# A change to a kernel

A Trainium2 kernel in raw Bass. Each change is traced through the code before it is run; then its result is given, and at the end why.

## The kernel

This version passes the check below.

~~~python
from contextlib import ExitStack
import concourse.bass as bass
from concourse import mybir
ALU = mybir.AluOpType
ACT = mybir.ActivationFunctionType
AX_X = mybir.AxisListType.X
F32 = mybir.dt.float32
I32 = mybir.dt.int32
U32 = mybir.dt.uint32
P = 128
BANK = 512
GF = 8
GS = GF // 2
T_RING = 3
SHARED_RING = 4
TURNED_RING = 6
BURST = 2
SUM_LAG = 5
LAST_SUM_LAG = 2
QUAD = 32
ORDER = ("first second",
         "turned0 cross0 turned0 cross0 first second",
         "turned0 cross1 turned1 cross0 turned0 cross1 cross1 cross0 first second",
         "cross0 turned1 cross2 turned0 cross1 turned2 cross0 turned1 turned2 cross0 turned1 turned2 first second")
PAUSE_AFTER = 4
EVAC_LEAD_0 = 2
EVAC_LEAD = 1
DVE_SHARE = {16: 7, 12: 5}
LAST_SHARE = {30: 9, 31: 11}
K_LEAD = 3
TR_STEP = (-4, -2, 4, 15)
Z_STEP = 6
MLP_STEP = {("l1", 0): (1, 11), ("l1", 1): (1, 17), ("l1", 2): (1, 21), ("l1", 3): (2, 2),
            ("l2", 0): (2, 11), ("l2", 1): (2, 18), ("l3", 0): (2, 23)}
LAST_STEP = {("l1", 0): (1, 10), ("l1", 1): (1, 13), ("l1", 2): (1, 16), ("l1", 3): (1, 18),
             ("l2", 0): (1, 21), ("l2", 1): (1, 23), ("l3", 0): (1, 26)}
def plan(fields):
    slots = []
    for h in range(fields // GF):
        f = [GF * h + x for x in range(GF)]
        n = 0
        for word in ORDER[h].split():
            if word[:-1] in ("cross", "turned"):
                kind, g, a = word[:-1], int(word[-1]), n // h
                new, old = f[2 * a:2 * a + 2], [GF * g + x for x in range(GF)]
                n += 1
                if kind == "cross":
                    slots.append(((kind, g, h, a), [[(new[x], j) for j in old] for x in (0, 1)]))
                else:
                    slots.append(((kind, g, h, a), [[(i, j) for i in old[x::2] for j in new] for x in (0, 1)]))
            elif word == "first":
                slots.append(((word, h, h, GS - 1),
                              [[(f[x], j) for j in f[2:8]] + [(f[4 + x], j) for j in f[6:8]] for x in (0, 1)]))
            else:
                slots.append(((word, h, h, GS - 1),
                              [[(f[2], j) for j in f[4:8]] + [(f[0], f[1]), (f[4], f[5])],
                               [(f[3], j) for j in f[4:8]] + [(f[3], f[2]), (f[7], f[6])]]))
    return slots
def runs(pairs):
    out = []
    for m, (i, _) in enumerate(pairs):
        if out and out[-1][0] == i:
            out[-1][2] += 1
        else:
            out.append([i, m, 1])
    return out
def z_columns(slots, dense):
    turned = [s for s, ((kind, *_), _) in enumerate(slots) if kind == "turned"]
    rest = QUAD - 2 * len(turned)
    pieces = [2 * P + QUAD * q + 2 * len(turned) + x for q in range(2 * P // QUAD) for x in range(rest)]
    dense_at, pieces = pieces[:dense], pieces[dense:]
    at, columns = 0, []
    for s, ((kind, *_), halves) in enumerate(slots):
        n = len(halves[0]) + len(halves[1])
        if kind == "turned":
            k = turned.index(s)
            columns.append([2 * P + q % 2 * P + q // 2 * QUAD + 2 * k + j for q in range(n // 2) for j in (0, 1)])
        elif n == 2 * GF and len(pieces) >= n:
            columns.append(pieces[:n])
            pieces = pieces[n:]
        else:
            columns.append(list(range(at, at + n)))
            at += n
    assert at == 2 * P and not pieces
    return columns, dense_at
def dlrm_tower(nc, dense, ids, tables, W1, b1, W2, b2, W3, KT, out):
    B, DC = dense.shape
    NF = len(tables)
    D = tables[0].shape[1]
    H1, H2 = W2.shape
    TILES = B // P
    NP = NF * (NF - 1) // 2
    GROUPS = NF // GF
    KC = W1.shape[0] // P
    M1, M2 = H1 // P, H2 // P
    SLOTS = plan(NF)
    NS = len(SLOTS)
    SIZE = [len(halves[0]) + len(halves[1]) for _, halves in SLOTS]
    K_AT = [sum(SIZE[:s]) for s in range(NS)]
    UPRIGHT = [s for s in range(NS) if SLOTS[s][0][0] != "turned"]
    TURNED = [s for s in range(NS) if SLOTS[s][0][0] == "turned"]
    Z_COLUMNS, DENSE_AT = z_columns(SLOTS, DC)
    ZB = KC - 2
    assert sum(SIZE) == NP and NP + DC == KC * P and KC == 4 and 2 * D == P and TILES % 2 == 0
    assert sorted(sum(Z_COLUMNS, DENSE_AT)) == list(range(KC * P))
    REST = QUAD - 2 * len(TURNED)
    assert len(TURNED) % BURST == 0 and DC % REST == 0
    MIXED = [n for n, s in enumerate(UPRIGHT) if Z_COLUMNS[s][0] >= ZB * P]
    LAST_MIXED = max(MIXED, default=-1)
    FIRST_BLOCK = 1 + max(n for n, s in enumerate(UPRIGHT) if Z_COLUMNS[s][0] < P)
    STEPS = TILES * NS
    first_right = [min(s for s, (k, _) in enumerate(SLOTS) if k[2] == g) for g in range(GROUPS)]
    first_own = [min(s for s, (k, _) in enumerate(SLOTS) if k[1] == k[2] == g) for g in range(GROUPS)]
    pairs = [{(min(x), max(x)) for half in halves for x in half} for _, halves in SLOTS]
    assert len(set().union(*pairs)) == NP
    last_right = [max(s for s, (k, _) in enumerate(SLOTS) if k[2] == g) for g in range(GROUPS)]
    MLPS = [(0,)] + [(2 * x - 1, 2 * x) for x in range(1, TILES // 2)] + [(TILES - 1,)]
    MLP_OF = {t: x for x, tiles in enumerate(MLPS) for t in tiles}
    upright_at = {(t, s): len(UPRIGHT) * t + n for t in range(TILES) for n, s in enumerate(UPRIGHT)}
    turned_at = {(t, s): len(TURNED) * t + n for t in range(TILES) for n, s in enumerate(TURNED)}
    bursts = len(TURNED) // BURST
    burst_at = {NS * t + TURNED[BURST * n + BURST - 1] + (LAST_SUM_LAG if t == TILES - 1 else SUM_LAG): (t, n)
                for t in range(TILES) for n in range(bursts)}
    assert len(burst_at) == TILES * bursts
    evac_at = {NS * t + TURNED[-1] + SUM_LAG: t for t in range(TILES - 1)}
    STACKS = GROUPS * GS
    UNITS = [[range(0, GS), *(range(x, x + 1) for x in range(GS, STACKS))]]
    UNITS += [[range(GS * g, GS * g + GS) for g in range(GROUPS)]] * (TILES - 1)
    def unit_of(t, stack):
        return next(n for n, unit in enumerate(UNITS[t]) if stack in unit)
    uses = []
    for n, unit in enumerate(UNITS[0]):
        g, a = unit[0] // GS, unit[0] % GS
        uses.append((first_right[g] + g * a - 1, "tr", 0, n))
    for t in range(1, TILES):
        for g in range(GROUPS):
            uses.append((NS * t + TR_STEP[g], "tr", t, g))
    for t in range(TILES - 1):
        uses.append((NS * (t + 1) + Z_STEP, "z", t, 0))
    for x, tiles in enumerate(MLPS[:-1]):
        for (what, m), at in (LAST_STEP if tiles[-1] == TILES - 2 else MLP_STEP).items():
            uses.append((NS * (tiles[-1] + at[0]) + at[1], what, x, m))
    uses.sort(key=lambda x: x[0])
    ordinal = {use[1:]: n for n, use in enumerate(uses)}
    for x, tiles in enumerate(MLPS[:-1]):
        order = [ordinal["z", t, 0] for t in tiles] + [ordinal["l1", x, m] for m in range(M1)]
        order += [ordinal["l2", x, m] for m in range(M2)] + [ordinal["l3", x, 0]]
        assert order == sorted(order) and (x == 0 or ordinal["l2", x - 1, M2 - 1] < ordinal["l1", x, 0])
    uses_at = {}
    for n, (at, *use) in enumerate(uses):
        uses_at.setdefault(at, []).append((n, *use))
    ctx = ExitStack()
    with ctx:
        def sb(name, shape, dt):
            return ctx.enter_context(nc.sbuf_tensor(name, shape, dt))
        def sem(name):
            return ctx.enter_context(nc.semaphore(name))
        kst = sb("kst", [P, NP * D // 2], F32)
        E = sb("E", [P, 2, NF, D], F32)
        eT = sb("eT", [P, 2, NF // 2, P], F32)
        prod = sb("prod", [P, SHARED_RING, 2 * BANK], F32)
        prod_t = sb("prod_t", [P, TURNED_RING, 2 * BANK], F32)
        z = sb("z", [P, 2, KC * P], F32)
        zT = sb("zT", [P, 2, KC, 2 * P], F32)
        h1T = sb("h1T", [P, M1, 2 * P], F32)
        h2T = sb("h2T", [P, M2, 2 * P], F32)
        w1 = sb("w1", [P, KC, H1], F32)
        w2 = sb("w2", [P, M1, H2], F32)
        w3 = sb("w3", [P, M2], F32)
        b1c = sb("b1c", [P, M1], F32)
        b2c = sb("b2c", [P, M2], F32)
        ident = sb("ident", [P, P], F32)
        ones = sb("ones", [P, 2 * QUAD - 2], F32)
        idx = sb("idx", [P, TILES, NF], I32)
        y = sb("y", [1, B], F32)
        pause = sb("pause", [P, BANK], F32)
        T = ctx.enter_context(nc.psum_tensor("T", [P, T_RING, 2 * BANK], F32))
        psE = ctx.enter_context(nc.psum_tensor("psE", [P, BANK], F32))
        psZ = ctx.enter_context(nc.psum_tensor("psZ", [P, BANK], F32))
        idx_first = sem("idx_first")
        idx_rest = sem("idx_rest")
        gathered_0 = [sem(f"gathered_0_{x}") for x in range(STACKS)]
        gathered = [[sem(f"gathered{u}_{g}") for g in range(GROUPS)] for u in range(2)]
        dense_in = [sem(f"dense_in{u}") for u in range(2)]
        weights_in = sem("weights_in")
        k_in = [sem(f"k_in{s}") for s in range(NS)]
        ident_0 = sem("ident_0")
        ident_1 = sem("ident_1")
        z_zero = sem("z_zero")
        ones_0 = sem("ones_0")
        ones_1 = sem("ones_1")
        paused = sem("paused")
        bank_full = sem("bank_full")
        bank_free = sem("bank_free")
        t_ready = sem("t_ready")
        mult_done = sem("mult_done")
        dve_reduced = sem("dve_reduced")
        act_reduced = sem("act_reduced")
        summed = sem("summed")
        z_block_out = sem("z_block_out")
        tail_pe = sem("tail_pe")
        tail_act = sem("tail_act")
        tail_dve = sem("tail_dve")
        y_out = sem("y_out")
        def share(t, s):
            return LAST_SHARE.get(s, DVE_SHARE[SIZE[s]]) if t == TILES - 1 else DVE_SHARE[SIZE[s]]
        ends = [T[:, (STEPS - 3 + x) % T_RING, BANK * y:BANK * y + P] for x in range(3) for y in (0, 1)]
        Z_OUT, L1_OUT = (ends[0], ends[4]), (psE[:, 0:P], ends[1], ends[2], ends[3])
        L2_OUT, L3_OUT = (ends[5], psZ[:, 0:P]), ends[0]
        LAST_ZT = (len(MLPS) - 1) % 2
        def k_cols(s):
            return slice(K_AT[s] * D // 2, (K_AT[s] + SIZE[s]) * D // 2)
        def place(t, s):
            return prod[:, upright_at[t, s] % SHARED_RING, :]
        def place_turned(t, s):
            return prod_t[:, turned_at[t, s] % TURNED_RING, :]
        def s_ring(t, s):
            return (NS * t + s) % T_RING
        block = ctx.enter_context(nc.Block())
        @block.sync
        def _(sp):
            def load_k(s):
                sp.dma_start(kst[:, k_cols(s)], KT[:, k_cols(s)]).then_inc(k_in[s], 16)
            def load_dense(t):
                to = z[:, t % 2, ZB * P:ZB * P + DC // REST * QUAD].rearrange("p (q c) -> p q c", c=QUAD)[:, :, QUAD - REST:QUAD]
                sp.dma_start(to, dense[bass.ts(t, P), :].rearrange("p (q c) -> p q c", c=REST)).then_inc(dense_in[t % 2], 16)
            def store_y(x):
                start, size = MLPS[x][0] * P, len(MLPS[x]) * P
                sp.dma_start(out[:, start:start + size], y[:, start:start + size]).then_inc(y_out, 16)
            sp.dma_start(idx[:, 0, :], ids[0:P, :]).then_inc(idx_first, 16)
            for s in range(NS):
                stack = GS * SLOTS[s][0][2] + SLOTS[s][0][3] - K_LEAD
                if SLOTS[s][0][2] > 0 and (stack < 0 or SLOTS[s][0][2:] != SLOTS[s - 1][0][2:]):
                    sp.wait_ge(gathered_0[max(0, stack)], 16 * 2)
                load_k(s)
                if s == first_own[1]:
                    sp.dma_start(idx[:, 1:TILES, :], ids[P:B, :].rearrange("(t p) f -> p t f", p=P)).then_inc(idx_rest, 16)
            sp.wait_ge(z_zero, 1)
            load_dense(0)
            load_dense(1)
            sp.wait_ge(gathered_0[STACKS - 1], 16 * 2)
            sp.dma_start(w1[:, :, :], W1.rearrange("(k p) m -> p k m", p=P)).then_inc(weights_in, 16)
            sp.dma_start(w2[:, :, :], W2.rearrange("(k p) m -> p k m", p=P)).then_inc(weights_in, 16)
            sp.dma_start(w3[:, :], W3).then_inc(weights_in, 16)
            sp.dma_start(b1c[:, :], b1).then_inc(weights_in, 16)
            sp.dma_start(b2c[:, :], b2).then_inc(weights_in, 16)
            for t in range(TILES):
                if t >= 1 and t + 1 < TILES:
                    sp.wait_ge(summed, bursts * t)
                    load_dense(t + 1)
                for x, tiles in enumerate(MLPS[:-1]):
                    if ordinal["l3", x, 0] < ordinal.get(("z", t, 0), len(uses)) and (
                            t == 0 or ordinal["l3", x, 0] >= ordinal["z", t - 1, 0]):
                        sp.wait_ge(bank_free, ordinal["l3", x, 0] + 1)
                        store_y(x)
            sp.wait_ge(tail_act, 6)
            store_y(len(MLPS) - 1)
            sp.wait_ge(y_out, 16 * len(MLPS))
        @block.gpsimd
        def _(pool):
            def gather(t, f):
                u, g = t % 2, f // GF
                if t == 0 and f == 0:
                    pool.wait_ge(idx_first, 16)
                if t == 1 and f == 0:
                    pool.wait_ge(idx_rest, 16)
                if t >= 1 and NS * (t - 1) + f > 0:
                    pool.wait_ge(mult_done, NS * (t - 1) + f)
                nc.gpsimd.indirect_dma_start(
                    out=E[:, u, f, :], out_offset=None, in_=tables[f],
                    in_offset=bass.IndirectOffsetOnAxis(ap=idx[:, t, f:f + 1].bitcast(U32), axis=0),
                ).then_inc(gathered[u][g] if t else gathered_0[f // 2], 16)
            def keep_apart(n):
                if n > 0:
                    pool.wait_ge(paused, n)
                nc.gpsimd.memset(pause[:, :], 0.0).then_inc(paused, 1)
            nc.gpsimd.memset(ident[:, :], 0.0).then_inc(ident_0, 1)
            nc.gpsimd.memset(z[:, :, ZB * P:KC * P], 0.0).then_inc(z_zero, 1)
            for f in range(GF):
                gather(0, f)
                if f % PAUSE_AFTER == PAUSE_AFTER - 1:
                    keep_apart(f // PAUSE_AFTER)
            pool.wait_ge(ident_0, 1)
            nc.gpsimd.affine_select(out=ident[:, :], in_=ident[:, :], compare_op=ALU.not_equal, fill=1.0,
                                    base=0, pattern=[[-1, P]], channel_multiplier=1).then_inc(ident_1, 1)
            for f in range(GF, NF):
                gather(0, f)
                if f % PAUSE_AFTER == PAUSE_AFTER - 1:
                    keep_apart(f // PAUSE_AFTER)
            for t in range(1, TILES):
                for f in range(NF):
                    gather(t, f)
        @block.scalar
        def _(act):
            def evacuate(n, what, x, m):
                act.wait_ge(bank_full, n + 1)
                if what == "tr":
                    unit = UNITS[x][m]
                    last = nc.scalar.activation(eT[:, x % 2, unit[0]:unit[-1] + 1, :],
                                                psE[:, 0:len(unit) * P].rearrange("p (a b) -> p a b", b=P), ACT.Copy)
                elif what == "z":
                    at = MLPS[MLP_OF[x]].index(x) * P
                    last = nc.scalar.activation(zT[:, MLP_OF[x] % 2, 0:ZB, at:at + P], psE[:, 0:ZB * P].rearrange("p (k b) -> p k b", b=P), ACT.Copy)
                else:
                    size = len(MLPS[x]) * P
                    if what == "l1":
                        last = nc.scalar.activation(h1T[:, m, 0:size], psE[:, 0:size], ACT.Relu, bias=b1c[:, m:m + 1])
                    elif what == "l2":
                        last = nc.scalar.activation(h2T[:, m, 0:size], psE[:, 0:size], ACT.Relu, bias=b2c[:, m:m + 1])
                    else:
                        last = nc.scalar.activation(y[:, MLPS[x][0] * P:MLPS[x][0] * P + size], psE[0:1, 0:size], ACT.Copy)
                last.then_inc(bank_free, 1)
            def evacuate_block(t):
                at = MLPS[MLP_OF[t]].index(t) * P
                act.wait_ge(summed, bursts * (t + 1))
                nc.scalar.activation(zT[:, MLP_OF[t] % 2, ZB:KC, at:at + P], psZ[:, 0:2 * P].rearrange("p (k b) -> p k b", b=P), ACT.Copy).then_inc(z_block_out, 1)
            def reduce(t, s):
                act.wait_ge(mult_done, NS * t + s + 1)
                if t == 0 and s == UPRIGHT[0]:
                    act.wait_ge(z_zero, 1)
                if s == UPRIGHT[0] and t >= 2:
                    act.wait_ge(bank_full, ordinal["z", t - 2, 0] + 1)
                    act.wait_ge(summed, bursts * (t - 1))
                for m in range(share(t, s), SIZE[s]):
                    x = place(t, s)[:, m * D:(m + 1) * D]
                    last = nc.scalar.activation(x, x, ACT.Copy, accum_out=z[:, t % 2, Z_COLUMNS[s][m]:Z_COLUMNS[s][m] + 1])
                last.then_inc(act_reduced, 1)
            evacs_at = {}
            for at, some in uses_at.items():
                lead = EVAC_LEAD_0 if at < NS else EVAC_LEAD
                evacs_at.setdefault(max(-1, at - lead), []).extend(some)
            first_layer = True
            for n, *use in evacs_at.get(-1, []):
                evacuate(n, *use)
            for t in range(TILES):
                for s in range(NS):
                    if NS * t + s in evac_at:
                        evacuate_block(evac_at[NS * t + s])
                    for n, what, x, m in evacs_at.get(NS * t + s, []):
                        if what == "l1" and first_layer:
                            act.wait_ge(weights_in, 5 * 16)
                            first_layer = False
                        evacuate(n, what, x, m)
                    if (t, s) in upright_at:
                        reduce(t, s)
                    if (t, s) == (TILES - 1, NS - 3):
                        act.wait_ge(tail_pe, 1)
                        nc.scalar.activation(zT[:, LAST_ZT, 0, 0:P], Z_OUT[0], ACT.Copy).then_inc(tail_act, 1)
                        evacuate_block(TILES - 1)
            act.wait_ge(tail_pe, 2)
            nc.scalar.activation(zT[:, LAST_ZT, 1, 0:P], Z_OUT[1], ACT.Copy).then_inc(tail_act, 1)
            for m in (0, 2):
                act.wait_ge(tail_pe, 3 + m)
                nc.scalar.activation(h1T[:, m, 0:P], L1_OUT[m], ACT.Relu, bias=b1c[:, m:m + 1]).then_inc(tail_act, 1)
            act.wait_ge(tail_pe, 3 + M1)
            nc.scalar.activation(h2T[:, 0, 0:P], L2_OUT[0], ACT.Relu, bias=b2c[:, 0:1]).then_inc(tail_act, 1)
            act.wait_ge(tail_pe, 3 + M1 + M2)
            nc.scalar.activation(y[:, B - P:B], L3_OUT[0:1], ACT.Copy).then_inc(tail_act, 1)
        @block.vector
        def _(dve):
            def multiply(t, s):
                (kind, g, h, a), _ = SLOTS[s]
                u = t % 2
                dve.wait_ge(t_ready, NS * t + s + 1)
                if kind == "turned":
                    if t == 0 or s == first_right[h] or SLOTS[s - 1][0][0] != "turned":
                        dve.wait_ge(bank_free, ordinal["tr", t, unit_of(t, GS * h + a)] + 1)
                    n = turned_at[t, s] - TURNED_RING
                    if n >= 0:
                        dve.wait_ge(summed, n // BURST + 1)
                    j = (GF * h) // 2 + a
                    nc.vector.tensor_tensor(place_turned(t, s).rearrange("p (q b) -> p q b", b=P),
                                            T[:, s_ring(t, s), :].rearrange("p (q b) -> p q b", b=P),
                                            eT[:, u, j:j + 1, :].broadcast_to([P, 2 * GS, P]), ALU.mult).then_inc(mult_done, 1)
                    return
                if s == first_own[h]:
                    if t == 0:
                        for x in range(GS * h, GS * h + GS):
                            dve.wait_ge(gathered_0[x], 16 * 2)
                    else:
                        dve.wait_ge(gathered[u][h], 16 * GF * ((t + 1) // 2))
                before = upright_at[t, s] - SHARED_RING + 1
                if before > 0:
                    dve.wait_ge(act_reduced, before)
                    dve.wait_ge(dve_reduced, before)
                p = place(t, s)[:, 0:SIZE[s] * D].rearrange("p (x m h) -> p x m h", x=2, h=D)
                ts = T[:, s_ring(t, s), :].rearrange("p (x m h) -> p x m h", x=2, h=D)
                right = E[:, u, GF * g:GF * g + GF, :]
                def twice(a, c):
                    return right[:, a:c, :].unsqueeze(1).broadcast_to([P, 2, c - a, D])
                if kind == "cross":
                    last = nc.vector.tensor_tensor(p, ts, twice(0, GF), ALU.mult)
                elif kind == "first":
                    nc.vector.tensor_tensor(p[:, :, 0:6, :], ts[:, :, 0:6, :], twice(2, 8), ALU.mult)
                    last = nc.vector.tensor_tensor(p[:, :, 6:8, :], ts[:, :, 6:8, :], twice(6, 8), ALU.mult)
                else:
                    nc.vector.tensor_tensor(p[:, :, 0:4, :], ts[:, :, 0:4, :], twice(4, 8), ALU.mult)
                    last = nc.vector.tensor_tensor(p[:, :, 4:6, :], ts[:, :, 4:6, :],
                                                   right.rearrange("p (k f) h -> p f k h", k=2)[:, 1:3, :, :], ALU.mult)
                last.then_inc(mult_done, 1)
            def reduce(t, s):
                k, at = share(t, s), Z_COLUMNS[s][0]
                assert Z_COLUMNS[s][:k] == list(range(at, at + k))
                dve.wait_ge(mult_done, NS * t + s + 1)
                nc.vector.tensor_reduce(z[:, t % 2, at:at + k], place(t, s)[:, 0:k * D].rearrange("p (n h) -> p n h", h=D),
                                        AX_X, ALU.add).then_inc(dve_reduced, 1)
            nc.vector.memset(ones[:, :], 0.0).then_inc(ones_0, 1)
            dve.wait_ge(ones_0, 1)
            for x in (0, 1):
                nc.vector.memset(ones[x * D:x * D + D, QUAD - 2 + x:QUAD - 1 + x], 1.0).then_inc(ones_1, 1)
            for at in range(STEPS + 1):
                t, s = at // NS, at % NS
                if at < STEPS:
                    multiply(t, s)
                    if t == 0 and s == UPRIGHT[0]:
                        dve.wait_ge(z_zero, 1)
                    if s == UPRIGHT[0] and t >= 2:
                        dve.wait_ge(bank_full, ordinal["z", t - 2, 0] + 1)
                        dve.wait_ge(summed, bursts * (t - 1))
                if at >= 1 and ((at - 1) // NS, (at - 1) % NS) in upright_at:
                    reduce((at - 1) // NS, (at - 1) % NS)
            def relu(o, x, bias):
                nc.vector.tensor_scalar(o, x, bias, 0.0, ALU.add, ALU.max).then_inc(tail_dve, 1)
            for m in (1, 3):
                dve.wait_ge(tail_pe, 3 + m)
                relu(h1T[:, m, 0:P], L1_OUT[m], b1c[:, m:m + 1])
            dve.wait_ge(tail_pe, 4 + M1)
            relu(h2T[:, 1, 0:P], L2_OUT[1], b2c[:, 1:2])
        @block.tensor
        def _(pe):
            def transpose_unit(t, n):
                unit = UNITS[t][n]
                if t > 0:
                    pe.wait_ge(gathered[t % 2][n], 16 * GF * ((t + 1) // 2))
                for at, x in enumerate(unit):
                    f = 2 * x
                    if t == 0:
                        pe.wait_ge(gathered_0[x], 16 * 2)
                    last = nc.tensor.transpose(psE[:, at * P:(at + 1) * P], E[:, t % 2, f:f + 2, :].rearrange("p f h -> p (f h)"), ident[:, :])
                last.then_inc(bank_full, 1)
            def transpose_z(t):
                pe.wait_ge(dve_reduced, len(UPRIGHT) * (t + 1))
                pe.wait_ge(act_reduced, len(UPRIGHT) * (t + 1))
                for k in range(ZB):
                    last = nc.tensor.transpose(psE[:, k * P:(k + 1) * P], z[:, t % 2, k * P:(k + 1) * P], ident[:, :])
                return last
            def layer(o, w, src, blocks, part):
                for k in range(blocks)[part]:
                    last = nc.tensor.matmul(o, w(k), src[:, k, :], start=(k == 0), stop=(k == blocks - 1))
                return last
            def dense_layer(what, x, m, size, o, part=slice(None)):
                if what == "l1":
                    return layer(o, lambda k: w1[:, k, m * P:(m + 1) * P], zT[:, x % 2, :, 0:size], KC, part)
                if what == "l2":
                    return layer(o, lambda k: w2[:, k, m * P:(m + 1) * P], h1T[:, :, 0:size], M1, part)
                return layer(o[0:1], lambda k: w3[:, k:k + 1], h2T[:, :, 0:size], M2, part)
            def wait_inputs(what, x, m):
                if what == "l1" and m == 0:
                    if x == 0:
                        pe.wait_ge(weights_in, 5 * 16)
                    pe.wait_ge(z_block_out, MLPS[x][-1] + 1)
            def use_bank(n, what, x, m):
                if n > 0:
                    pe.wait_ge(bank_free, n)
                if what == "tr":
                    transpose_unit(x, m)
                elif what == "z":
                    transpose_z(x).then_inc(bank_full, 1)
                else:
                    wait_inputs(what, x, m)
                    size = len(MLPS[x]) * P
                    dense_layer(what, x, m, size, psE[:, 0:size]).then_inc(bank_full, 1)
            def products(t, s):
                (kind, g, h, a), halves = SLOTS[s]
                if t == 0:
                    pe.wait_ge(k_in[s], 16)
                if t == 0 or s == first_right[h]:
                    pe.wait_ge(bank_free, ordinal["tr", t, unit_of(t, GS * h + a)] + 1)
                if NS * t + s >= T_RING:
                    pe.wait_ge(mult_done, NS * t + s - T_RING + 1)
                at = K_AT[s] * D // 2
                if kind == "turned":
                    for m in range(GS):
                        for x in (0, 1):
                            rows = slice(x * D, x * D + D)
                            last = nc.tensor.matmul(T[:, s_ring(t, s), x * BANK + m * P:x * BANK + (m + 1) * P],
                                                    kst[rows, at + m * P:at + (m + 1) * P], eT[rows, t % 2, GS * g + m, :],
                                                    start=True, stop=True)
                    last.then_inc(t_ready, 1)
                    return
                parts = [runs(half) for half in halves]
                order = [(x, *part) for both in zip(*parts) for x, part in enumerate(both)]
                order += [(x, *part) for x in (0, 1) for part in parts[x][min(map(len, parts)):]]
                for x, i, m, w in order:
                    rows = slice(x * D, x * D + D)
                    assert i % 2 == x
                    last = nc.tensor.matmul(T[:, s_ring(t, s), x * BANK + m * D:x * BANK + (m + w) * D],
                                            eT[rows, t % 2, i // 2, :], kst[rows, at + m * D:at + (m + w) * D], start=True, stop=True)
                last.then_inc(t_ready, 1)
            def sum_burst(t, n):
                pe.wait_ge(mult_done, NS * t + TURNED[BURST * n + BURST - 1] + 1)
                if n == 0 and t == 0:
                    pe.wait_ge(ones_1, 2)
                if n == 0 and t > 0:
                    pe.wait_ge(z_block_out, t)
                if n == 0:
                    pe.wait_ge(dve_reduced, len(UPRIGHT) * t + LAST_MIXED + 1)
                    pe.wait_ge(act_reduced, len(UPRIGHT) * t + LAST_MIXED + 1)
                    pe.wait_ge(dense_in[t % 2], 16 * (t // 2 + 1))
                    for k in (0, 1):
                        nc.tensor.matmul(psZ[:, k * P:(k + 1) * P], z[:, t % 2, (ZB + k) * P:(ZB + k + 1) * P], ident[:, :],
                                         is_transpose=True, start=(k == 0), stop=False)
                for k in range(BURST * n, BURST * n + BURST):
                    p = place_turned(t, TURNED[k])
                    for c in range(P // QUAD):
                        last = nc.tensor.matmul(psZ[c * QUAD:(c + 1) * QUAD, 0:2 * P], ones[:, QUAD - 2 - 2 * k:2 * QUAD - 2 - 2 * k],
                                                p[:, 2 * c * P:(2 * c + 2) * P], start=False, stop=(k == len(TURNED) - 1))
                last.then_inc(summed, 1)
            pe.wait_ge(ident_1, 1)
            for n, *use in uses_at.get(-1, []):
                use_bank(n, *use)
            for at in range(STEPS):
                products(at // NS, at % NS)
                for n, *use in uses_at.get(at, []):
                    use_bank(n, *use)
                if at in burst_at and at < STEPS - 1:
                    sum_burst(*burst_at[at])
            def transpose_last(k, slots):
                pe.wait_ge(dve_reduced, len(UPRIGHT) * (TILES - 1) + slots)
                pe.wait_ge(act_reduced, len(UPRIGHT) * (TILES - 1) + slots)
                nc.tensor.transpose(Z_OUT[k], z[:, (TILES - 1) % 2, k * P:(k + 1) * P], ident[:, :]).then_inc(tail_pe, 1)
            def last_l1(m, k):
                return nc.tensor.matmul(L1_OUT[m], w1[:, k, m * P:(m + 1) * P], zT[:, LAST_ZT, k, 0:P], start=(k == 2), stop=(k == 1))
            pe.wait_ge(mult_done, STEPS - 2)
            transpose_last(0, FIRST_BLOCK)
            for at in range(STEPS - 1, STEPS + LAST_SUM_LAG):
                if at in burst_at:
                    sum_burst(*burst_at[at])
            pe.wait_ge(bank_free, len(uses))
            pe.wait_ge(z_block_out, TILES)
            for m in range(M1):
                if m == 2:
                    pe.wait_ge(mult_done, STEPS - 1)
                for k in (2, 3):
                    last_l1(m, k)
            pe.wait_ge(tail_act, 1)
            for m in range(M1):
                last_l1(m, 0)
            pe.wait_ge(mult_done, STEPS)
            transpose_last(1, len(UPRIGHT))
            pe.wait_ge(tail_act, 2)
            for m in range(M1):
                last_l1(m, 1).then_inc(tail_pe, 1)
            for k in range(M1):
                if k % 2:
                    pe.wait_ge(tail_dve, k // 2 + 1)
                else:
                    pe.wait_ge(tail_act, 3 + k // 2)
                for m in range(M2):
                    last = nc.tensor.matmul(L2_OUT[m], w2[:, k, m * P:(m + 1) * P], h1T[:, k, 0:P], start=(k == 0), stop=(k == M1 - 1))
                    if k == M1 - 1:
                        last.then_inc(tail_pe, 1)
            for k in range(M2):
                if k:
                    pe.wait_ge(tail_dve, 3)
                else:
                    pe.wait_ge(tail_act, 5)
                last = nc.tensor.matmul(L3_OUT[0:1], w3[:, k:k + 1], h2T[:, k, 0:P], start=(k == 0), stop=(k == M2 - 1))
            last.then_inc(tail_pe, 1)
def kernel(**inputs):
    import numpy as np
    import concourse.bacc as bacc
    from concourse.bass_utils import run_bass_kernel_spmd
    nc = bacc.Bacc("TRN2", target_bir_lowering=False, num_devices=1)
    arrays = {}
    def given(name, a):
        a = np.ascontiguousarray(a)
        arrays[name] = a
        return nc.dram_tensor(name, a.shape, mybir.dt.from_np(a.dtype), kind="ExternalInput").ap()
    fields = inputs["ids"].shape[1]
    args = [given(n, inputs[n]) for n in ("dense_ctx", "ids")]
    args.append([given(f"tbl_{f}", inputs[f"tbl_{f}"]) for f in range(fields)])
    def number(i, j):
        i, j = min(i, j), max(i, j)
        return i * (fields - 1) - i * (i - 1) // 2 + j - i - 1
    slots = plan(fields)
    W1 = np.asarray(inputs["W_top1"])
    pairs = W1.shape[0] - inputs["dense_ctx"].shape[1]
    columns, dense_at = z_columns(slots, W1.shape[0] - pairs)
    W1z = np.empty_like(W1)
    for s, (_, halves) in enumerate(slots):
        W1z[columns[s]] = W1[[number(i, j) for i, j in halves[0] + halves[1]]]
    W1z[dense_at] = W1[pairs:]
    args += [given("W_top1", W1z), given("b_top1", np.asarray(inputs["b_top1"]).reshape(-1, P).T),
             given("W_top2", inputs["W_top2"]), given("b_top2", np.asarray(inputs["b_top2"]).reshape(-1, P).T),
             given("W_top3", np.asarray(inputs["W_top3"]).reshape(-1, P).T)]
    k = np.asarray(inputs["L0_rec_kernel"])
    rows = [np.concatenate([k[:, number(i, j), :].T if i < j else k[:, number(i, j), :]
                            for _, halves in slots for i, j in halves[x]], axis=1) for x in (0, 1)]
    args.append(given("K_T", np.concatenate(rows, axis=0)))
    batch = inputs["ids"].shape[0]
    out = nc.dram_tensor("y_out_dram", (1, batch), F32, kind="ExternalOutput").ap()
    dlrm_tower(nc, *args, out)
    r = run_bass_kernel_spmd(nc, [arrays], core_ids=[0])
    return r.results[0]["y_out_dram"].reshape(batch, 1)
~~~

## The check

Each version is built for the chip and then run in the instruction-level simulator with its race detector on. The run must end, and the outputs must be finite and agree with the reference within bounds. A version can fail by a data race, a semaphore race, a deadlock, NaN or inf, wrong values, a read of memory that it has not written, or a refusal by the build. The simulator fills memory that was never written with NaN and refuses most reads of bytes that still belong to an earlier tile. The race detector takes semaphore waits and drains, with what follows from them, as order. Queue order serves between TensorE's matmuls and transposes, except in the row-tile case below; on another engine it does not order a compute instruction's write after an earlier compute instruction's read, whatever the distance. It also counts as data races, when nothing orders them, two engines on one PSUM bank and 32-partition quadrant, reads included; two matmuls from different row tiles of one tiling mode into one bank and quadrant; and two Pool instructions in which different Q7 cores both read or both write the same 16 partitions, the cores being counted from each operand's start partition. A wait on an engine's compute instruction covers its earlier compute instructions. Most reads of SBUF or PSUM bytes last written under another tensor's name are refused, padding included.

## Change 1, to the kernel above

~~~diff
--- before.py
+++ after.py
@@ -12,9 +12,9 @@
 GF = 8
 GS = GF // 2
 T_RING = 3
-SHARED_RING = 4
-TURNED_RING = 6
-BURST = 2
+SHARED_RING = 6
+TURNED_RING = 8
+BURST = 4
 SUM_LAG = 5
 LAST_SUM_LAG = 2
 QUAD = 32
@@ -25,9 +25,10 @@
 PAUSE_AFTER = 4
 EVAC_LEAD_0 = 2
 EVAC_LEAD = 1
-DVE_SHARE = {16: 7, 12: 5}
+DVE_SHARE = 7
 LAST_SHARE = {30: 9, 31: 11}
 K_LEAD = 3
+MIXED_CROSS = (0, 1, 3)
 TR_STEP = (-4, -2, 4, 15)
 Z_STEP = 6
 MLP_STEP = {("l1", 0): (1, 11), ("l1", 1): (1, 17), ("l1", 2): (1, 21), ("l1", 3): (2, 2),
@@ -49,13 +50,16 @@
                 else:
                     slots.append(((kind, g, h, a), [[(i, j) for i in old[x::2] for j in new] for x in (0, 1)]))
             elif word == "first":
-                slots.append(((word, h, h, GS - 1),
-                              [[(f[x], j) for j in f[2:8]] + [(f[4 + x], j) for j in f[6:8]] for x in (0, 1)]))
+                slots.append(((word, h, h, GS - 1), [[(i, j) for i in (f[x], f[x + 2]) for j in f[4:8]] for x in (0, 1)]))
             else:
                 slots.append(((word, h, h, GS - 1),
-                              [[(f[2], j) for j in f[4:8]] + [(f[0], f[1]), (f[4], f[5])],
-                               [(f[3], j) for j in f[4:8]] + [(f[3], f[2]), (f[7], f[6])]]))
+                              [[(f[i + 4 * k], f[j + 4 * k]) for k in (0, 1) for i, j in ((2, 1), (0, 2), (0, 3))],
+                               [(f[i + 4 * k], f[j + 4 * k]) for k in (0, 1) for i, j in ((1, 0), (3, 1), (3, 2))]]))
     return slots
+def bank_of(kind, x):
+    return 1 - x if kind == "second" else x
+def placed(kind, halves):
+    return halves[1] + halves[0] if kind == "second" else halves[0] + halves[1]
 def runs(pairs):
     out = []
     for m, (i, _) in enumerate(pairs):
@@ -69,13 +73,15 @@
     rest = QUAD - 2 * len(turned)
     pieces = [2 * P + QUAD * q + 2 * len(turned) + x for q in range(2 * P // QUAD) for x in range(rest)]
     dense_at, pieces = pieces[:dense], pieces[dense:]
+    cross = [s for s, ((kind, *_), _) in enumerate(slots) if kind == "cross"]
+    mixed = [cross[n] for n in MIXED_CROSS]
     at, columns = 0, []
     for s, ((kind, *_), halves) in enumerate(slots):
         n = len(halves[0]) + len(halves[1])
         if kind == "turned":
             k = turned.index(s)
             columns.append([2 * P + q % 2 * P + q // 2 * QUAD + 2 * k + j for q in range(n // 2) for j in (0, 1)])
-        elif n == 2 * GF and len(pieces) >= n:
+        elif s in mixed:
             columns.append(pieces[:n])
             pieces = pieces[n:]
         else:
@@ -104,7 +110,7 @@
     assert sum(SIZE) == NP and NP + DC == KC * P and KC == 4 and 2 * D == P and TILES % 2 == 0
     assert sorted(sum(Z_COLUMNS, DENSE_AT)) == list(range(KC * P))
     REST = QUAD - 2 * len(TURNED)
-    assert len(TURNED) % BURST == 0 and DC % REST == 0
+    assert len(TURNED) % BURST == 0 and DC % REST == 0 and len(UPRIGHT) % 2 == 0 and SHARED_RING % 2 == 0
     MIXED = [n for n, s in enumerate(UPRIGHT) if Z_COLUMNS[s][0] >= ZB * P]
     LAST_MIXED = max(MIXED, default=-1)
     FIRST_BLOCK = 1 + max(n for n, s in enumerate(UPRIGHT) if Z_COLUMNS[s][0] < P)
@@ -116,6 +122,11 @@
     last_right = [max(s for s, (k, _) in enumerate(SLOTS) if k[2] == g) for g in range(GROUPS)]
     MLPS = [(0,)] + [(2 * x - 1, 2 * x) for x in range(1, TILES // 2)] + [(TILES - 1,)]
     MLP_OF = {t: x for x, tiles in enumerate(MLPS) for t in tiles}
+    REDUCES = [[tuple(UPRIGHT[n:n + 2]) for n in range(0, len(UPRIGHT), 2)] for t in range(TILES)]
+    REDUCES[-1][-1:] = [(s,) for s in UPRIGHT[-2:]]
+    def reduces_of(n):
+        t, n = divmod(n, len(UPRIGHT))
+        return sum(map(len, REDUCES[:t])) + sum(UPRIGHT.index(some[0]) < n for some in (REDUCES[t] if t < TILES else []))
     upright_at = {(t, s): len(UPRIGHT) * t + n for t in range(TILES) for n, s in enumerate(UPRIGHT)}
     turned_at = {(t, s): len(TURNED) * t + n for t in range(TILES) for n, s in enumerate(TURNED)}
     bursts = len(TURNED) // BURST
@@ -172,7 +183,7 @@
         ident = sb("ident", [P, P], F32)
         ones = sb("ones", [P, 2 * QUAD - 2], F32)
         idx = sb("idx", [P, TILES, NF], I32)
-        y = sb("y", [1, B], F32)
+        y = sb("y", [1, 2, 2 * P], F32)
         pause = sb("pause", [P, BANK], F32)
         T = ctx.enter_context(nc.psum_tensor("T", [P, T_RING, 2 * BANK], F32))
         psE = ctx.enter_context(nc.psum_tensor("psE", [P, BANK], F32))
@@ -203,7 +214,7 @@
         tail_dve = sem("tail_dve")
         y_out = sem("y_out")
         def share(t, s):
-            return LAST_SHARE.get(s, DVE_SHARE[SIZE[s]]) if t == TILES - 1 else DVE_SHARE[SIZE[s]]
+            return LAST_SHARE.get(s, DVE_SHARE) if t == TILES - 1 else DVE_SHARE
         ends = [T[:, (STEPS - 3 + x) % T_RING, BANK * y:BANK * y + P] for x in range(3) for y in (0, 1)]
         Z_OUT, L1_OUT = (ends[0], ends[4]), (psE[:, 0:P], ends[1], ends[2], ends[3])
         L2_OUT, L3_OUT = (ends[5], psZ[:, 0:P]), ends[0]
@@ -226,7 +237,7 @@
                 sp.dma_start(to, dense[bass.ts(t, P), :].rearrange("p (q c) -> p q c", c=REST)).then_inc(dense_in[t % 2], 16)
             def store_y(x):
                 start, size = MLPS[x][0] * P, len(MLPS[x]) * P
-                sp.dma_start(out[:, start:start + size], y[:, start:start + size]).then_inc(y_out, 16)
+                sp.dma_start(out[:, start:start + size], y[:, x % 2, 0:size]).then_inc(y_out, 16)
             sp.dma_start(idx[:, 0, :], ids[0:P, :]).then_inc(idx_first, 16)
             for s in range(NS):
                 stack = GS * SLOTS[s][0][2] + SLOTS[s][0][3] - K_LEAD
@@ -308,7 +319,9 @@
                     elif what == "l2":
                         last = nc.scalar.activation(h2T[:, m, 0:size], psE[:, 0:size], ACT.Relu, bias=b2c[:, m:m + 1])
                     else:
-                        last = nc.scalar.activation(y[:, MLPS[x][0] * P:MLPS[x][0] * P + size], psE[0:1, 0:size], ACT.Copy)
+                        if x >= 2:
+                            act.wait_ge(y_out, 16 * (x - 1))
+                        last = nc.scalar.activation(y[:, x % 2, 0:size], psE[0:1, 0:size], ACT.Copy)
                 last.then_inc(bank_free, 1)
             def evacuate_block(t):
                 at = MLPS[MLP_OF[t]].index(t) * P
@@ -355,7 +368,8 @@
             act.wait_ge(tail_pe, 3 + M1)
             nc.scalar.activation(h2T[:, 0, 0:P], L2_OUT[0], ACT.Relu, bias=b2c[:, 0:1]).then_inc(tail_act, 1)
             act.wait_ge(tail_pe, 3 + M1 + M2)
-            nc.scalar.activation(y[:, B - P:B], L3_OUT[0:1], ACT.Copy).then_inc(tail_act, 1)
+            act.wait_ge(y_out, 16 * (len(MLPS) - 2))
+            nc.scalar.activation(y[:, LAST_ZT, 0:P], L3_OUT[0:1], ACT.Copy).then_inc(tail_act, 1)
         @block.vector
         def _(dve):
             def multiply(t, s):
@@ -382,28 +396,31 @@
                 before = upright_at[t, s] - SHARED_RING + 1
                 if before > 0:
                     dve.wait_ge(act_reduced, before)
-                    dve.wait_ge(dve_reduced, before)
+                    dve.wait_ge(dve_reduced, reduces_of(before))
                 p = place(t, s)[:, 0:SIZE[s] * D].rearrange("p (x m h) -> p x m h", x=2, h=D)
                 ts = T[:, s_ring(t, s), :].rearrange("p (x m h) -> p x m h", x=2, h=D)
                 right = E[:, u, GF * g:GF * g + GF, :]
-                def twice(a, c):
-                    return right[:, a:c, :].unsqueeze(1).broadcast_to([P, 2, c - a, D])
                 if kind == "cross":
-                    last = nc.vector.tensor_tensor(p, ts, twice(0, GF), ALU.mult)
+                    last = nc.vector.tensor_tensor(p, ts, right.unsqueeze(1).broadcast_to([P, 2, GF, D]), ALU.mult)
                 elif kind == "first":
-                    nc.vector.tensor_tensor(p[:, :, 0:6, :], ts[:, :, 0:6, :], twice(2, 8), ALU.mult)
-                    last = nc.vector.tensor_tensor(p[:, :, 6:8, :], ts[:, :, 6:8, :], twice(6, 8), ALU.mult)
+                    rights = right[:, 4:8, :].rearrange("p f h -> p (f h)").unsqueeze(1).broadcast_to([P, 4, 4 * D])
+                    last = nc.vector.tensor_tensor(place(t, s).rearrange("p (k m) -> p k m", k=4),
+                                                   T[:, s_ring(t, s), :].rearrange("p (k m) -> p k m", k=4), rights, ALU.mult)
                 else:
-                    nc.vector.tensor_tensor(p[:, :, 0:4, :], ts[:, :, 0:4, :], twice(4, 8), ALU.mult)
-                    last = nc.vector.tensor_tensor(p[:, :, 4:6, :], ts[:, :, 4:6, :],
-                                                   right.rearrange("p (k f) h -> p f k h", k=2)[:, 1:3, :, :], ALU.mult)
+                    rights = bass.AP(right.tensor, right.offset, [list(right.ap[0]), [D, 2], [4 * D, 2], [1, 3 * D]])
+                    last = nc.vector.tensor_tensor(p.rearrange("p x (k m) h -> p x k (m h)", k=2),
+                                                   ts[:, :, 0:6, :].rearrange("p x (k m) h -> p x k (m h)", k=2), rights, ALU.mult)
                 last.then_inc(mult_done, 1)
-            def reduce(t, s):
-                k, at = share(t, s), Z_COLUMNS[s][0]
-                assert Z_COLUMNS[s][:k] == list(range(at, at + k))
-                dve.wait_ge(mult_done, NS * t + s + 1)
-                nc.vector.tensor_reduce(z[:, t % 2, at:at + k], place(t, s)[:, 0:k * D].rearrange("p (n h) -> p n h", h=D),
-                                        AX_X, ALU.add).then_inc(dve_reduced, 1)
+            def reduce(t, some):
+                k, at = share(t, some[0]), Z_COLUMNS[some[0]][0]
+                by = Z_COLUMNS[some[-1]][0] - at if len(some) > 1 else P
+                for n, s in enumerate(some):
+                    assert share(t, s) == k and Z_COLUMNS[s][:k] == list(range(at + n * by, at + n * by + k))
+                dve.wait_ge(mult_done, NS * t + some[-1] + 1)
+                ring = upright_at[t, some[0]] % SHARED_RING
+                p = prod[:, ring:ring + len(some), 0:k * D].rearrange("p x (n h) -> p x n h", h=D)
+                to = z[:, t % 2, at:at + k]
+                nc.vector.tensor_reduce(bass.AP(to.tensor, to.offset, [list(to.ap[0]), [by, len(some)], [1, k]]), p, AX_X, ALU.add).then_inc(dve_reduced, 1)
             nc.vector.memset(ones[:, :], 0.0).then_inc(ones_0, 1)
             dve.wait_ge(ones_0, 1)
             for x in (0, 1):
@@ -417,8 +434,10 @@
                     if s == UPRIGHT[0] and t >= 2:
                         dve.wait_ge(bank_full, ordinal["z", t - 2, 0] + 1)
                         dve.wait_ge(summed, bursts * (t - 1))
-                if at >= 1 and ((at - 1) // NS, (at - 1) % NS) in upright_at:
-                    reduce((at - 1) // NS, (at - 1) % NS)
+                t, s = (at - 1) // NS, (at - 1) % NS
+                for some in REDUCES[t] if at >= 1 else []:
+                    if some[-1] == s:
+                        reduce(t, some)
             def relu(o, x, bias):
                 nc.vector.tensor_scalar(o, x, bias, 0.0, ALU.add, ALU.max).then_inc(tail_dve, 1)
             for m in (1, 3):
@@ -439,7 +458,7 @@
                     last = nc.tensor.transpose(psE[:, at * P:(at + 1) * P], E[:, t % 2, f:f + 2, :].rearrange("p f h -> p (f h)"), ident[:, :])
                 last.then_inc(bank_full, 1)
             def transpose_z(t):
-                pe.wait_ge(dve_reduced, len(UPRIGHT) * (t + 1))
+                pe.wait_ge(dve_reduced, reduces_of(len(UPRIGHT) * (t + 1)))
                 pe.wait_ge(act_reduced, len(UPRIGHT) * (t + 1))
                 for k in range(ZB):
                     last = nc.tensor.transpose(psE[:, k * P:(k + 1) * P], z[:, t % 2, k * P:(k + 1) * P], ident[:, :])
@@ -494,7 +513,8 @@
                 for x, i, m, w in order:
                     rows = slice(x * D, x * D + D)
                     assert i % 2 == x
-                    last = nc.tensor.matmul(T[:, s_ring(t, s), x * BANK + m * D:x * BANK + (m + w) * D],
+                    bank = bank_of(kind, x) * BANK
+                    last = nc.tensor.matmul(T[:, s_ring(t, s), bank + m * D:bank + (m + w) * D],
                                             eT[rows, t % 2, i // 2, :], kst[rows, at + m * D:at + (m + w) * D], start=True, stop=True)
                 last.then_inc(t_ready, 1)
             def sum_burst(t, n):
@@ -504,7 +524,7 @@
                 if n == 0 and t > 0:
                     pe.wait_ge(z_block_out, t)
                 if n == 0:
-                    pe.wait_ge(dve_reduced, len(UPRIGHT) * t + LAST_MIXED + 1)
+                    pe.wait_ge(dve_reduced, reduces_of(len(UPRIGHT) * t + LAST_MIXED + 1))
                     pe.wait_ge(act_reduced, len(UPRIGHT) * t + LAST_MIXED + 1)
                     pe.wait_ge(dense_in[t % 2], 16 * (t // 2 + 1))
                     for k in (0, 1):
@@ -526,7 +546,7 @@
                 if at in burst_at and at < STEPS - 1:
                     sum_burst(*burst_at[at])
             def transpose_last(k, slots):
-                pe.wait_ge(dve_reduced, len(UPRIGHT) * (TILES - 1) + slots)
+                pe.wait_ge(dve_reduced, reduces_of(len(UPRIGHT) * (TILES - 1) + slots))
                 pe.wait_ge(act_reduced, len(UPRIGHT) * (TILES - 1) + slots)
                 nc.tensor.transpose(Z_OUT[k], z[:, (TILES - 1) % 2, k * P:(k + 1) * P], ident[:, :]).then_inc(tail_pe, 1)
             def last_l1(m, k):
@@ -588,8 +608,8 @@
     pairs = W1.shape[0] - inputs["dense_ctx"].shape[1]
     columns, dense_at = z_columns(slots, W1.shape[0] - pairs)
     W1z = np.empty_like(W1)
-    for s, (_, halves) in enumerate(slots):
-        W1z[columns[s]] = W1[[number(i, j) for i, j in halves[0] + halves[1]]]
+    for s, ((kind, *_), halves) in enumerate(slots):
+        W1z[columns[s]] = W1[[number(i, j) for i, j in placed(kind, halves)]]
     W1z[dense_at] = W1[pairs:]
     args += [given("W_top1", W1z), given("b_top1", np.asarray(inputs["b_top1"]).reshape(-1, P).T),
              given("W_top2", inputs["W_top2"]), given("b_top2", np.asarray(inputs["b_top2"]).reshape(-1, P).T),
~~~

### Trace

1. Hunks in order.
   - Constants: `SHARED_RING` 6, `TURNED_RING` 8, `BURST` 4, flat `DVE_SHARE` 7, new `MIXED_CROSS`.
   - `plan`: new pair lists for "first" and "second". `bank_of` and `placed` swap halves of "second".
   - `z_columns`: mixed slots chosen by index. One assert extended.
   - `REDUCES` and `reduces_of`: renumber `dve_reduced`.
   - `y`: from [1, B] to [1, 2, 256], with changed stores and two new waits on `y_out`.
   - `share`: no size lookup.
   - `multiply`: one instruction each for first and second, with a hand-built AP on E.
   - DVE `reduce`: two ring places per instruction, with a hand-built AP on z.
   - PE: waits through `reduces_of`, and the output bank through `bank_of`.
   - Host: W1 rows follow `placed`.

2. Slot numbers. ORDER gives NS = 32. TURNED = 2,4,8,10,12,19,21,23,25,26,28,29 (12). UPRIGHT = 0,1,3,5,6,7,9,11,13,14,15,16,17,18,20,22,24,27,30,31 (20). "first" has 16 pairs and "second" 12, so 28 = C(8,2) per group. The total is 24·16 + 4·16 + 4·12 = 496.

3. Do the z columns still fill exactly? REST = 8 gives 64 pieces, and dense takes 16. Cross numbers 0, 1, 3 are slots 3, 5, 11, taking 48 from 344, 408 and 472. The other uprights take 9·16 + 4·16 + 4·12 = 256. Both parts of the final assert hold. The first seven columns of a mixed slot lie within one run of eight, so the share assert holds.

4. Is "second" multiplied by the right fields? Half 1, pairs (1,0),(3,1),(3,2) and the same plus 4, goes to bank 0 and needs right fields 0,1,2,4,5,6. Half 0, (2,1),(0,2),(0,3), goes to bank 1 and needs 1,2,3,5,6,7. The AP `[D, 2], [4 * D, 2], [1, 3 * D]` yields exactly those, ending at 8·D inside the group. `placed` lists half 1 first, matching prod. All i of half 0 are even and of half 1 odd, so `i % 2 == x` holds. "first" uses f4..f7 four times over 4×256 columns, which matches its lists.

5. Do row tiles meet in a bank through the swap? In one slot rows 0-63 write bank 1 only and rows 64-127 bank 0 only. Against the slot three steps earlier, `pe.wait_ge(mult_done, NS * t + s - T_RING + 1)` covers the DVE read that itself waited for those matmuls. Closed.

6. Paired reduce. Pairs are (0,1),(3,5),(6,7),(9,11),...,(24,27),(30,31), with the last tile's final pair split. An upright number starting a pair is even and the ring is 6, so `ring:ring + 2` never wraps. For (9,11), at = 56 and by = 416. For (17,18), at = 136 and by = 12. All steps stay inside the z half. ACT begins at column 7 of each place, outside the DVE read; in the last tile slots 30 and 31 are single reduces with 9 and 11. Input is 4-D and output 3-D on SBUF, within VectorE's patterns.

7. Does a ring wait ask for a reduce not yet issued? Upright 6 asks `reduces_of(1)` = 1, pair (0,1), issued after multiply(2). Upright 8 asks `reduces_of(3)` = 2, pair (3,5), issued after multiply(6), which is upright 4. The pattern repeats, and 20 per tile maps to 10 reduces. After the last tile `reduces_of` counts 11 for it. No cycle there.

8. Bursts. They end at slots 10, 23, 29. PE runs them at 15, 28, 34, or at 12, 25, 31 in the last tile. Turned number 8 (slot 25) waits `summed` 1. Number 12 (next tile, slot 2) waits 2, met by position 28. Number 16 (slot 12) waits 3, met by position 34. LAST_MIXED = 7 asks pair (9,11), issued after multiply(12). In the last tile the burst stands at 12, after products(12), so DVE can get there; ACT reaches slot 11 with only uses up to position 12, which precede the burst. The evacuation at slot 29 follows the transpose behind products(31), and that transpose needs multiplies only up to 29. No hang.

9. Z tail: FIRST_BLOCK. Slot 16 holds 120..135 and is upright 11, so FIRST_BLOCK = 12 and `reduces_of` gives six pairs, ending at (15,16). Block 0 is complete. z reuse keeps the two waits at slot 0, ahead of pair (0,1).

10. Space. kst 63488, E and eT 32768, prod 24576, prod_t 32768, z 4096, zT 8192, h1T and h2T 6144, w1 and w2 12288, y 2048, pause 2048, and small ones under 1 KiB plus idx: about 185 KiB before idx, at 128 B per tile. It fits for any plausible batch.

11. y. ACT writes `y[:, x % 2, 0:size]` after `act.wait_ge(y_out, 16 * (x - 1))`, meant to say that stores 0..x-2 landed. Who increments `y_out`? Every `store_y`, 16 each, all on one semaphore. Between `store_y(0)` and `store_y(1)` SP waits only on `summed` and `bank_free`, never on `y_out`. For x = 2 the wait is for 16. SP may issue store 1 once ACT has evacuated l3 of x = 1, which stands earlier in ACT's own stream than this wait. So stores 0 and 1 can both be in flight.

12. Can 16 be reached without store 0 complete? The Trainium skill's DMA page says a DMA's semaphore counts engines that finish independently, that completion is not FIFO per issuing engine, and that two DMAs in flight on one semaphore can meet a threshold before the first has landed. On HWDGE a k < 16 store even posts 16 − k at once. Increments of store 1 can therefore satisfy the wait meant for store 0.

13. Does another line close it? The kernel's other reused DMA semaphores are guarded: `load_dense(t + 1)` follows `summed`, `dense_in` is split by parity, the gathers that reuse `gathered` follow `mult_done`, and `gathered_0` and `weights_in` are waited at their full 32 and 80. The old `y_out` was waited only at its full total. The new waits are partial, with a later increment unordered against them. With four tiles the final `act.wait_ge(y_out, 16 * (len(MLPS) - 2))` is 16 while store 1 may be in flight; with more tiles x = 2 meets it first. Only two tiles would make the wait 0. B is not printed, but the `t >= 2` code points to more.

14. Weighing: the pair plan, swapped banks, paired reduce, ring waits and bursts all close. The partial wait on the shared `y_out` has no closing line. It is foremost a semaphore race, with the overwrite of `y` under store x-2 its consequence. The forecast is that the race detector reports the semaphore.

Verdict before the run: it fails with a semaphore race (chance of passing: 8 in 100).

### Result

The version failed with a semaphore race.

~~~text
SemaphoreRace: Activation (I-3590) waits for semaphore $178 y_out >= 16, which can be met by SP (I-112) (incremented it to 16) and also by SP (I-118) (incremented it to 32): on hardware the wait may pass after either.
~~~

## Trying a fix

Steps 11 to 13 found this fault: Activation's I-3590 is a partial wait for `y_out` >= 16, meant for store 0. SP's I-112 raises the count to 16 and I-118 to 32, and nothing orders I-118 after the wait. The closing Activation wait on `y_out` shares the slip.

~~~diff
--- before.py
+++ after.py
@@ -213,5 +213,5 @@
         tail_act = sem("tail_act")
         tail_dve = sem("tail_dve")
-        y_out = sem("y_out")
+        y_out = [sem(f"y_out{u}") for u in range(2)]
         def share(t, s):
             return LAST_SHARE.get(s, DVE_SHARE) if t == TILES - 1 else DVE_SHARE
@@ -238,5 +238,5 @@
             def store_y(x):
                 start, size = MLPS[x][0] * P, len(MLPS[x]) * P
-                sp.dma_start(out[:, start:start + size], y[:, x % 2, 0:size]).then_inc(y_out, 16)
+                sp.dma_start(out[:, start:start + size], y[:, x % 2, 0:size]).then_inc(y_out[x % 2], 16)
             sp.dma_start(idx[:, 0, :], ids[0:P, :]).then_inc(idx_first, 16)
             for s in range(NS):
@@ -267,5 +267,6 @@
             sp.wait_ge(tail_act, 6)
             store_y(len(MLPS) - 1)
-            sp.wait_ge(y_out, 16 * len(MLPS))
+            for u in range(2):
+                sp.wait_ge(y_out[u], 16 * len(MLPS[u::2]))
         @block.gpsimd
         def _(pool):
@@ -321,5 +322,5 @@
                     else:
                         if x >= 2:
-                            act.wait_ge(y_out, 16 * (x - 1))
+                            act.wait_ge(y_out[x % 2], 16 * (x // 2))
                         last = nc.scalar.activation(y[:, x % 2, 0:size], psE[0:1, 0:size], ACT.Copy)
                 last.then_inc(bank_free, 1)
@@ -369,5 +370,5 @@
             nc.scalar.activation(h2T[:, 0, 0:P], L2_OUT[0], ACT.Relu, bias=b2c[:, 0:1]).then_inc(tail_act, 1)
             act.wait_ge(tail_pe, 3 + M1 + M2)
-            act.wait_ge(y_out, 16 * (len(MLPS) - 2))
+            act.wait_ge(y_out[LAST_ZT], 16 * ((len(MLPS) - 1) // 2))
             nc.scalar.activation(y[:, LAST_ZT, 0:P], L3_OUT[0:1], ACT.Copy).then_inc(tail_act, 1)
         @block.vector
~~~

Each half of `y` gets its own semaphore. Before the write for x, exactly x // 2 stores used that half, and store x follows ACT's write through `bank_free` or `tail_act`, so its increment comes after the wait. SP's two final waits together count every store. The cost is one more semaphore and no space. Store x-2 needs nothing later from ACT, so no cycle appears. The remaining risk is a second fault in the paired reduce or the bursts. Chance of passing: 89 in 100.

The patched version passed the check.

The pass confirms that `y_out` split by half clears the semaphore race, and no second fault showed behind it in the simulator; the patched version was not run on a chip. The patch cures the fault: store x still follows the evacuation that waited on its own half. It keeps the two-half `y` and the overlap of neighbouring stores, and gives up one semaphore. The tail wait was mended too, but no run tested that hunk alone.

## Why change 1 failed

The deciding rule is on the Trainium skill's DMA page: with two DMAs in flight on one semaphore, the later one's engine increments can fill the earlier one's count. On a DMA semaphore, an increment that a wait did not count is safe only when it is ordered after the wait or after the increments that the wait counted.

In the first kernel `y` was [1, B], ACT never waited on `y_out`, and SP waited only for the full total. By the page's rule a chip running the failing version could overwrite `y` while store 0 still reads it. The distance between the stores may make this rare, but neither version was run on a chip here.

The trace in hindsight. The forecast was right. Steps 11, 12 and 13 decided it, and they hold. Step 13 left B open, since it is not printed, and step 10 left the idx size open for the same reason. The message settles that a wait for 16 exists. The closings of steps 3 to 9 are supported by the patched version, which keeps those lines and passes in the simulator.

To carry over. When an engine waits for a partial count on a DMA semaphore, as here after a buffer became a ring, check that every later increment of that semaphore is ordered after the wait or after the increments that the wait counts.
